# A change to a kernel

A Trainium2 kernel in raw Bass. Each change is traced through the code before it is run; then its result is given, and at the end why.

## The inputs

From the reference program:

~~~python
kernel_name = 'mk_sandwich_d1_jaxref_r8_d1d55c'
~~~

The reference program's inputs, by name, type and shape:

~~~text
L0_attn_x: float32 [4, 1024, 128]
L0_attn_W_dq: float32 [128, 32]
L0_attn_W_uq: float32 [32, 128]
L0_attn_W_dkv: float32 [128, 32]
L0_attn_W_uk: float32 [32, 128]
L0_attn_W_uv: float32 [32, 128]
L0_attn_W_o: float32 [128, 128]
L0_ffn_wqkv: float32 [2, 128, 1536]
L0_ffn_q_scale: float32 [2, 64]
L0_ffn_k_scale: float32 [2, 64]
L0_ffn_wo: float32 [2, 512, 128]
L0_ffn_ln_g: float32 [2, 128]
L0_ffn_ln_b: float32 [2, 128]
L0_ffn_w1: float32 [2, 128, 682]
L0_ffn_b1: float32 [2, 682]
L0_ffn_w2: float32 [2, 341, 128]
L0_ffn_b2: float32 [2, 128]
~~~

## The kernel

This version passes the check below. Parts that the changes do not touch are left out, as marked.

~~~python
from contextlib import ExitStack
import numpy as np
import concourse.bass as bass
from concourse import mybir
F32 = mybir.dt.float32
BF16 = mybir.dt.bfloat16
ALU = mybir.AluOpType
ACT = mybir.ActivationFunctionType
AX = mybir.AxisListType
B, S, D = 4, 1024, 128
P = 128
NT = B * S // P
TB = S // P
NCH = NT // 4
NH, DK, DC = 16, 8, 32
HG = 4
NG = NH // HG
# ... lines 18 to 21 left out
VA = DK + 1
# ... lines 23 to 26 left out
DEPTH, HEADS, DH, WIN = 2, 8, 64, 64
INNER = HEADS * DH
QK_SCALE = 8.0
KEYS = 3 * WIN
HID = int(D * 4 * 2 / 3)
HC = 114
HCS = [HC, HC, HID - 2 * HC]
# ... lines 34 to 40 left out
def load_group(sp, io, sb, b, g):
    into = sb["stack_in"][g]
    q_src = io["q_parts"][b, g].rearrange("a d j n -> (a d) (j n)").unsqueeze(1).broadcast_to((3 * DK, 3, HG * S))
    k_src = io["k_parts"][b, g].rearrange("d r j n -> (d r) (j n)").unsqueeze(0).broadcast_to((3, 3 * DK, HG * S))
    sp.dma_start(sb["qs"][0:ROWS, g, :, :], q_src).then_inc(into, 16)
    sp.dma_start(sb["ks"][0:ROWS, g, :, :], k_src).then_inc(into, 16)
    sp.dma_start(sb["qs"][ROWS:KROWS, g, :, :], io["c_zero"]).then_inc(into, 16)
    sp.dma_start(sb["vs"][g][:, 0:TB * HG * VA], sb["v_all"][:, g, bass.ts(b, TB), :].rearrange("p t a -> p (t a)")).then_inc(into, 16)
def project(nc, io, sb):
    with ExitStack() as ctx:
        def tile(name, shape, dt=F32):
            return ctx.enter_context(nc.sbuf_tensor(name, shape, dt))
        def sem(name):
            return ctx.enter_context(nc.semaphore(name))
        stats = tile("p_stats", [P, 2, 4, 6])
        mv = tile("p_mv", [P, 2, 4, 2])
        rstd = tile("p_rstd", [P, 2, 4])
        ve = tile("p_ve", [P, 2, 4])
        xn = tile("p_xn", [P, 2, 4, D])
        xnT = tile("p_xnT", [P, 2, 512])
        cT = tile("p_cT", [2 * DC, 2, 512])
        rem = tile("p_rem", [P, 2, 2, 512])
        parts = tile("p_parts", [P, 2, 2, 3, 512], BF16)
        w_given = tile("p_w_given", [2 * DC, D])
        psT = ctx.enter_context(nc.psum_tensor("p_psT", [P, 2, 512], F32))
        psC = ctx.enter_context(nc.psum_tensor("p_psC", [P, 2, 512], F32))
        psQK = ctx.enter_context(nc.psum_tensor("p_psQK", [P, 2, 512], F32))
        psV = ctx.enter_context(nc.psum_tensor("p_psV", [P, 512], F32))
        x_first, x_rest, w_in = sem("x_first"), sem("x_rest"), sem("w_in")
        stats_done, mean_done, var_done, rstd_done = sem("stats_done"), sem("mean_done"), sem("var_done"), sem("rstd_done")
        xn_done, xnT_done, xnT_copied = sem("xn_done"), sem("xnT_done"), sem("xnT_copied")
# ... lines 72 to 78 stand in the diff
        @block.sync
        def _(sp):
            sp.dma_start(sb["x"][:, 0:4, :], x_v[:, 0:4, :]).then_inc(x_first, 16)
            sp.dma_start(sb["x"][:, 4:NT, :], x_v[:, 4:NT, :]).then_inc(x_rest, 16)
            sp.dma_start(sb["ks"][ROWS:KROWS, :, :, :], io["c_sel"]).then_inc(sb["const_in"], 16)
            for dst, src in ((sb["ident_b"], io["c_ident_b"]), (sb["mask_q"], io["c_mask_q"]), (sb["mask_k"], io["c_mask_k"])):
                sp.dma_start(dst, src).then_inc(sb["const_in"], 16)
            def send(pair, par):
                c = pair * 2 + par
                sp.wait_ge(parts_done, 2 * c + 2)
                cols = slice(512 * par, 512 * par + 512)
                for a in range(3):
                    sp.dma_start(io["q_parts"][pair, :, a, :, :, cols].rearrange("g d j n -> g (d j) n"),
                                 parts[:, par, 0, a, :]).then_inc(parts_out[par], 16)
                    sp.dma_start(io["k_parts"][pair, :, :, a, :, cols].rearrange("g d j n -> (g d) j n"),
                                 parts[:, par, 1, a, :]).then_inc(parts_out[par], 16)
            send(0, 0)
            send(0, 1)
# ... lines 97 to 109 stand in the diff
                     (w_given[0:DC, :], io["W_uq"]), (w_given[DC:2 * DC, :], io["W_uk"]),
                     (sb["w_ukv"][DC:2 * DC, D:2 * D], io["W_uv"])]
            for dst, src in loads:
                act.dma_start(dst, src).then_inc(w_in, 16)
# ... lines 114 to 117 left out
            def copy_c(c, par):
                act.wait_ge(c_done, c + 1)
                ge(act, v_done, c - 1)
                act.activation(cT[:, par, :], psC[0:2 * DC, par, :], ACT.Copy).then_inc(c_copied, 1)
            def copy_v(c, par):
                act.wait_ge(v_done, c + 1)
                for g in range(NG):
                    src = psV[:, :].rearrange("p (t g j d) -> p g t j d", t=4, g=NG, j=HG)[:, g]
                    dst = sb["v_all"][:, g, bass.ts(c, 4), :].rearrange("p t (j a) -> p t j a", a=VA)[:, :, :, 0:DK]
# ... lines 127 to 143 left out
        def _(pool):
            pool.memset(sb["mhalf"], -0.5).then_inc(ones_set, 1)
            pool.memset(sb["eps"], EPS).then_inc(ones_set, 1)
            def powers(c, par):
                pool.wait_ge(mean_done, c + 1)
                ge(pool, xn_done, c - 1)
                pool.tensor_tensor(ve[:, par, :], mv[:, par, :, 1], sb["eps"][:, 0:4], ALU.add).then_inc(var_done, 1)
                pool.wait_ge(var_done, c + 1)
                pool.tensor_tensor(rstd[:, par, :], ve[:, par, :], sb["mhalf"][:, 0:4], ALU.pow).then_inc(rstd_done, 1)
            pool.wait_ge(ones_set, 3)
            powers(0, 0)
            powers(1, 1)
            with pool.Fori(1, NCH // 2) as pair:
                for par in range(2):
                    powers(pair * 2 + par, par)
        @block.vector
        def _(dve):
# ... lines 161 to 179 left out
            def cut(c, par):
                if not isinstance(c, int) or c >= 2:
                    dve.wait_ge(parts_out[par], (c - par) * (8 * 6))
                for w in range(2):
                    dve.wait_ge(qk_done, 2 * c + w + 1)
                    dve.tensor_copy(parts[:, par, w, 0, :], psQK[:, w, :]).then_inc(hi_done, 1)
                    dve.wait_ge(hi_done, 2 * c + w + 1)
                    dve.tensor_tensor(rem[:, par, w, :], psQK[:, w, :], parts[:, par, w, 0, :], ALU.subtract).then_inc(rem1_done, 1)
                    dve.wait_ge(rem1_done, 2 * c + w + 1)
                    dve.tensor_copy(parts[:, par, w, 1, :], rem[:, par, w, :]).then_inc(mid_done, 1)
                    dve.wait_ge(mid_done, 2 * c + w + 1)
                    dve.tensor_tensor(parts[:, par, w, 2, :], rem[:, par, w, :], parts[:, par, w, 1, :], ALU.subtract).then_inc(parts_done, 1)
            dve.wait_ge(x_first, 16)
            mean(0, 0)
            dve.wait_ge(w_in, 16 * 6)
# ... lines 195 to 213 left out
        def _(pe):
            pe.wait_ge(w_in, 16 * 6)
# ... lines 216 to 226 left out
            def heads(c, par):
                pe.wait_ge(c_copied, c + 1)
                ge(pe, rem1_done, 2 * c - 1)
                pe.matmul(psQK[:, 0, :], sb["w_uq"][0:DC, :], cT[0:DC, par, :], start=True, stop=True).then_inc(qk_done, 1)
                ge(pe, rem1_done, 2 * c)
                pe.matmul(psQK[:, 1, :], sb["w_ukv"][DC:2 * DC, 0:D], cT[DC:2 * DC, par, :], start=True, stop=True).then_inc(qk_done, 1)
# ... lines 233 to 236 left out
                i.then_inc(v_done, 1)
# ... lines 238 to 256 left out
def attend(nc, io, sb):
    with ExitStack() as ctx:
        def tile(name, shape, dt=F32):
            return ctx.enter_context(nc.sbuf_tensor(name, shape, dt))
        def sem(name):
            return ctx.enter_context(nc.semaphore(name))
        qs, ks, vs = sb["qs"], sb["ks"], sb["vs"]
        prob = [tile(f"a_prob{r}", [P, HG, 512]) for r in range(3)]
        oT = tile("a_oT", [P, 2, 512])
# ... lines 266 to 271 left out
        spare = tile("a_spare", [P, 6])
        psM = ctx.enter_context(nc.psum_tensor("a_psM", [P, 3, 512], F32))
        psE = ctx.enter_context(nc.psum_tensor("a_psE", [P, 3, 512], F32))
        psO = ctx.enter_context(nc.psum_tensor("a_psO", [P, 2, 512], F32))
        psOb = psO[:, :, :].bitcast(BF16)
        nm_in = [sem("nm_in_a"), sem("nm_in_b")]
        max_ready, max_read = sem("max_ready"), sem("max_read")
# ... lines 279 to 283 left out
        block = ctx.enter_context(nc.Block())
        NSTAGE = B * NG
        @block.sync
        def _(sp):
            def send_maxima(s, g, half):
# ... lines 289 to 294 stand in the diff
                    e = b * NG + g
                    send_maxima(e, g, 1)
                    send_maxima(e + 1, (g + 1) % NG, 0)
                    sp.wait_ge(av_done, e * NEG_ + NEG_ + C_AV)
                    load_group(sp, io, sb, b + 1, g)
            for g in range(NG):
                e = (B - 1) * NG + g
                send_maxima(e, g, 1)
                if g < NG - 1:
                    send_maxima(e + 1, g + 1, 0)
            for half in range(2):
                sp.wait_ge(nm_in[half], 16 * NSTAGE)
        @block.gpsimd
        def _(pool):
            for g in range(NG):
                pool.memset(vs[g][:, TB * HG * VA:], 0.0).then_inc(pad_set, 1)
        @block.tensor
        def _(pe):
# ... lines 313 to 337 left out
            def values(e, g, n):
# ... lines 339 to 345 left out
                for j in range(HG):
                    mm = pe.matmul(psO[32 * j:32 * j + 32, qc, q0:512],
                                   vs[g][:, kt * HG * VA + j * VA:kt * HG * VA + j * VA + 32],
                                   prob[n % 3][:, j, 0:512 - q0], start=(kt == 0), stop=(kt == 4 * qc + 3),
                                   skip_group_check=True)
                mm.then_inc(av_done, 1)
            def turn_maxima(s, half):
                pe.wait_ge(nm_parts, 2 * s + half + 1)
                pe.wait_ge(o_copied, 2 * s - 1 + half + C_O)
# ... lines 355 to 404 left out
        def _(act):
# ... lines 406 to 413 left out
            def copy_maxima(s, half):
                act.wait_ge(nm_T, 2 * s + half + 1)
                if not isinstance(s, int) or s > 0:
                    act.wait_ge(nm_in[half], 16 * s)
                cols = slice(512 * half, 512 * half + 512)
                act.activation(nmT[:, cols], psOb[0:NM, half, 0:512], ACT.Copy).then_inc(nm_copied, 1)
            def copy_outputs(e, qc):
                act.wait_ge(av_done, e * NEG_ + (4 if qc == 0 else NEG_) + C_AV)
                act.wait_ge(o_T, 2 * e + qc - 1 + C_T)
                act.activation(oT[:, qc, :], psO[:, qc, :], ACT.Copy).then_inc(o_copied, 1)
# ... lines 424 to 443 left out
        def _(dve):
# ... lines 445 to 455 left out
            def cut_maxima(s, half, k):
                step = s * 8 + 4 * half
                tiles = slice(4 * half, 4 * half + 4)
                part = [nmp[:, tiles, :, a].rearrange("p i j -> p (i j)") for a in range(3)]
                if k == 0:
                    upto = NM_A if half == 0 else NMU
                    dve.wait_ge(max_read, s * NMU + upto + C_MAX)
                    dve.tensor_reduce(nm[:, half, :], mx[:, 0, tiles, :, 0:half + 1].rearrange("p i j k -> p (i j) k"), AX.X, ALU.max, negate=True).then_inc(nm_step, 1)
                    return
                dve.wait_ge(nm_step, step + k)
                if k == 1:
                    ge(dve, nm_T, 2 * s + half - 1)
                    dve.tensor_copy(part[0], nm[:, half, :]).then_inc(nm_step, 1)
                if k == 2:
                    dve.tensor_tensor(nmr[:, half, :], nm[:, half, :], part[0], ALU.subtract).then_inc(nm_step, 1)
                if k == 3:
                    dve.tensor_copy(part[1], nmr[:, half, :]).then_inc(nm_step, 1)
                if k == 4:
                    dve.tensor_tensor(part[2], nmr[:, half, :], part[1], ALU.subtract).then_inc(nm_parts, 1)
            def outputs(b, e, g, qc):
# ... lines 476 to 480 left out
                dve.tensor_tensor(out, ps[:, :, :, 0:DK], rec[:, qc, :, :].unsqueeze(3).broadcast_to((P, 4, HG, DK)), ALU.mult).then_inc(o_read, 1)
# ... lines 482 to 504 left out
def pipelined(eng, n, ring, steps):
    deepest = max(lag for lag, _ in steps)
    first = -(-(deepest + ring) // ring) * ring
    last = n // ring * ring
    def slot(s, place, whole):
        for lag, fn in steps:
            if whole or 0 <= s - lag < n:
                fn(s - lag, (place - lag) % ring)
    first = min(first, last)
    for s in range(first):
        slot(s, s % ring, False)
    if first < last:
        with eng.Fori(first // ring, last // ring) as k:
            for r in range(ring):
                slot(k * ring + r, r, True)
    for s in range(last, n + deepest):
        slot(s, s % ring, False)
def at_least(eng, sem, base, t, k):
# ... lines 523 to 528 stand in the diff
            return ctx.enter_context(nc.sbuf_tensor(name, shape, dt))
        def sem(name):
            return ctx.enter_context(nc.semaphore("m_" + name))
# ... lines 532 to 537 left out
        an = tile("m_an", [P, 2, 4, D])
        psT = ctx.enter_context(nc.psum_tensor("m_psT", [P, 2, 512], F32))
        psA = ctx.enter_context(nc.psum_tensor("m_psA", [P, 4, 512], F32))
        w_in, o_staged, oT_done, oT_copied, a_done = sem("w_in"), sem("o_staged"), sem("oT_done"), sem("oT_copied"), sem("a_done")
# ... lines 542 to 544 left out
        rstd_done = [sem("rstd_a"), sem("rstd_x")]
        an_done, x1_done, xf_done = sem("an_done"), sem("x1_done"), sem("xf_done")
        block = ctx.enter_context(nc.Block())
# ... lines 548 to 553 stand in the diff
            def turn(c, r):
                at_least(pe, o_staged, 0, c, 1)
                at_least(pe, oT_copied, 0, c, -1)
                p = r % 2
                for t in range(4):
                    i = pe.transpose(psT[:, p, t * P:(t + 1) * P], oc[:, p, t, :], sb["ident"])
                i.then_inc(oT_done, 1)
            def project_out(c, r):
                at_least(pe, oT_copied, 0, c, 1)
                at_least(pe, an_done, 0, c, -3)
                for t in range(4):
                    i = pe.matmul(psA[:, r, t * P:(t + 1) * P], ocT[:, r % 2, t, :], sb["w_o"], start=True, stop=True)
                i.then_inc(a_done, 1)
            pipelined(pe, NCH, 4, [(0, turn), (0, project_out)])
        @block.scalar
        def _(act):
            def copy(c, r):
                at_least(act, oT_done, 0, c, 1)
                at_least(act, a_done, 0, c, -1)
                act.activation(ocT[:, r % 2, :, :].rearrange("p t c -> p (t c)"), psT[:, r % 2, :], ACT.Copy).then_inc(oT_copied, 1)
            pipelined(act, NCH, 4, [(0, copy)])
        @block.gpsimd
        def _(pool):
            def powers(w):
                def fn(c, r):
                    p = r % 2
                    at_least(pool, mean_done[w], 0, c, 1)
                    pool.tensor_tensor(ve[:, w, p, :], mv[:, w, p, :, 1], sb["eps"][:, 0:4], ALU.add).then_inc(var_done[w], 1)
                    at_least(pool, var_done[w], 0, c, 1)
                    pool.tensor_tensor(rstd[:, w, p, :], ve[:, w, p, :], sb["mhalf"][:, 0:4], ALU.pow).then_inc(rstd_done[w], 1)
                return fn
            pipelined(pool, NCH, 4, [(0, powers(0)), (1, powers(1))])
        @block.vector
        def _(dve):
            def stage(c, r):
                at_least(dve, oT_done, 0, c, -1)
                dve.tensor_copy(oc[:, r % 2, :, :], sb["o_tok"][:, bass.ts(c, 4), :]).then_inc(o_staged, 1)
# ... lines 591 to 614 left out
            def layers_input(c, r):
                p = r % 2
                at_least(dve, rstd_done[1], 0, c, 1)
                for t in range(4):
                    i = dve.tensor_scalar(sb["xf"][:, c * 4 + t, :], sb["x"][:, c * 4 + t, :], mv[:, 1, p, t, 0:1],
                                          rstd[:, 1, p, t:t + 1], ALU.subtract, ALU.mult)
                i.then_inc(xf_done, 1)
            pipelined(dve, NCH, 4, [(0, stage), (1, moments_a), (3, layers_input), (2, residual)])
def window(nc, io, sb, layer):
    base = layer * NT
    with ExitStack() as ctx:
        def tile(name, shape, dt=F32):
# ... lines 627 to 634 stand in the diff
        sq = tile("w_sq", [P, 2 * INNER])
        ss, ssm, rn = tile("w_ss", [P, 2, 16]), tile("w_ssm", [P, 2, 16]), tile("w_rn", [P, 2, 16])
        raw = tile("w_raw", [P, 2, 2 * INNER])
        t1, t2 = tile("w_t1", [P, 2 * INNER]), tile("w_t2", [P, 2 * INNER])
        rot = tile("w_rot", [P, 2, 2 * INNER])
        qT, kT = tile("w_qT", [P, 2, 4, P]), tile("w_kT", [P, 2, 4, KEYS])
        v = [tile(f"w_v{r}", [P, INNER]) for r in range(4)]
        vb = [tile(f"w_vb{r}", [P, INNER]) for r in range(4)]
        nmx, bias = tile("w_nmx", [P, 2, HEADS]), tile("w_bias", [P, 2, HEADS])
# ... lines 644 to 646 left out
        oT = tile("w_oT", [P, 4, P])
        psQK = ctx.enter_context(nc.psum_tensor("w_psQK", [P, 2, 512], F32))
        psV = ctx.enter_context(nc.psum_tensor("w_psV", [P, 512], F32))
# ... lines 650 to 656 stand in the diff
        qk_done, v_done, sq_done, ss_done, ssm_done, rn_done = (sem(x) for x in ("qk_done", "v_done", "sq_done", "ss_done", "ssm_done", "rn_done"))
        v_copied, raw_done, t1_done, t2_done, rot_done, unit_done = (sem(x) for x in ("v_copied", "raw_done", "t1_done", "t2_done", "rot_done", "unit_done"))
        qkT_done, qT_copied, kT_copied, prev_copied = sem("qkT_done"), sem("qT_copied"), sem("kT_copied"), sem("prev_copied")
# ... lines 660 to 663 left out
        block = ctx.enter_context(nc.Block())
        def halves(eng, s, t, k):
            if isinstance(t, int) and 2 * t + k <= 0:
                return
            eng.wait_ge(s, base * 2 + t * 2 + k)
        def slots(eng, slot):
            for s in range(8):
                slot(s, s % 4, False)
            with eng.Fori(2, NT // 4 - 1) as k:
                for r in range(4):
                    slot(k * 4 + r, r, True)
            for s in range(NT - 4, NT + 4):
# ... lines 676 to 686 stand in the diff
            def spread_v(t, r):
                at_least(sp, v_copied, base, t, 1)
                halves(sp, av_done, t, -4)
# ... lines 690 to 696 stand in the diff
                p = r % 2
                pe.wait_ge(xc_in[p], (base + t - p) * 8 + 16)
                at_least(pe, pT_copied[0], base, t, -4)
                at_least(pe, hT_copied, base, t, 0)
                pe.transpose(psT[:, 0, 0:P], xc[:, p, :], sb["ident"]).then_inc(xT_done, 1)
            def project_qk(t, r, w):
                if w == 0:
# ... lines 704 to 713 stand in the diff
                at_least(pe, pT_copied[1], base, t, -1)
                for w in range(2):
                    for c in range(4):
                        i = pe.transpose(psT[:, w, c * P:(c + 1) * P], rot[:, r % 2, w * INNER + c * P:w * INNER + (c + 1) * P], sb["ident"])
                i.then_inc(qkT_done, 1)
            def scores(t, r, w):
# ... lines 720 to 725 left out
                pe.matmul(psS[:, w, :].rearrange("p (c k) -> p c k", c=4), sb["ident_b"],
                          sb["mask_w"][:, t % TB, :].unsqueeze(1).broadcast_to((P, 4, P)), start=True, stop=False, skip_group_check=True)
# ... lines 728 to 744 left out
            def values(t, r, b):
                at_least(pe, pT_copied[b], base, t, 1)
                if b == 0:
                    at_least(pe, xf_done, base, t, 0)
                    pe.wait_ge(vb_in[r], (base + t - r) * 8 + 32)
                    if not isinstance(t, int) or t > 0:
                        rb = (r - 1) % 4
                        pe.wait_ge(vb_in[rb], (base + t - 1 - rb) * 8 + 32)
                for u, src in ((0, vb[r]), (1, v[r])):
                    for i4 in range(4):
                        h = 4 * b + i4
                        c, w = h // 2, h % 2
                        i = pe.matmul(psO[DH * w:DH * w + DH, c * P + WIN * u:c * P + WIN * (u + 1)], src[:, h * DH:(h + 1) * DH],
                                      pT[:, b, i4, WIN * u:WIN * (u + 1)], start=True, stop=True, skip_group_check=True)
                i.then_inc(av_done, 1)
# ... lines 760 to 766 stand in the diff
                    return whole or 0 <= t < NT
                r2, r3 = (r - 2) % 4, (r - 3) % 4
# ... lines 769 to 785 left out
                    values(s - 3, r3, 0)
                if runs(s + 2):
# ... lines 788 to 794 stand in the diff
        @block.scalar
        def _(act):
            def copy_hT(t, r):
                p = r % 2
                at_least(act, xT_done, base, t, 1)
                at_least(act, v_done, base, t, -1)
                at_least(act, carried, base, t, 0)
                act.activation(hT[0:WIN, p, 0:P], psT[0:WIN, 0, 0:P], ACT.Copy)
                act.activation(hT[WIN:P, p, 1:P + 1], psT[WIN:P, 0, 0:P], ACT.Copy).then_inc(hT_copied, 1)
            def copy_raw(t, r):
                halves(act, qk_done, t, 2)
                for used in (t1_done, t2_done):
                    at_least(act, used, base, t, -1)
                act.activation(raw[:, r % 2, :].rearrange("p (w n) -> p w n", w=2), psQK[:, :, :], ACT.Copy).then_inc(raw_done, 1)
# ... lines 809 to 812 left out
            def copy_v(t, r):
# ... lines 814 to 817 left out
                act.activation(v[r][:, :], psV[:, :], ACT.Copy).then_inc(v_copied, 1)
# ... lines 819 to 821 left out
            def exps(t, r, w):
                p = r % 2
                halves(act, bias_done, t, w + 1)
                for c in range(4):
                    n = 4 * w + c
                    i = act.activation(prob[:, p, w, c, :], psS[:, w, c * P:(c + 1) * P], ACT.Exp,
                                       bias=bias[:, p, n:n + 1], scale=QK_SCALE, accum_out=den[:, p, n:n + 1])
# ... lines 829 to 833 left out
            def copy_oT(t, r):
                halves(act, av_done, t, 2)
                at_least(act, y_done, base, t, 0)
                act.activation(oT[:, :, :], psO[:, :].rearrange("p (c n) -> p c n", c=4), ACT.Copy).then_inc(oT_copied, 1)
# ... lines 838 to 858 left out
            act.wait_ge(zeroed, layer * 3 + 3)
# ... lines 860 to 863 left out
        def _(pool):
            def rotate(t, r):
                at_least(pool, raw_done, base, t, 1)
                at_least(pool, rot_done, base, t, 0)
                out, src = (x.rearrange("p (w h u d) -> p w h u d", w=2, h=HEADS, u=2) for x in (t2[:, :], raw[:, r % 2, :]))
                for half in range(2):
                    for w in range(2):
                        tab = sin[:, t % TB, w, half * 32:half * 32 + 32].unsqueeze(1).broadcast_to((P, HEADS, 32))
                        i = pool.tensor_tensor(out[:, w, :, half, :], src[:, w, :, 1 - half, :], tab, ALU.mult)
                i.then_inc(t2_done, 1)
                at_least(pool, t1_done, base, t, 1)
                at_least(pool, t2_done, base, t, 1)
                at_least(pool, qkT_done, base, t, -1)
                pool.tensor_tensor(rot[:, r % 2, :], t1[:, :], t2[:, :], ALU.add).then_inc(rot_done, 1)
            def norms(t, r):
                p = r % 2
                at_least(pool, ssm_done, base, t, 1)
                at_least(pool, unit_done, base, t, -1)
                pool.tensor_tensor(rn[:, p, :], ssm[:, p, :], sb["mhalf"][:, 0:16], ALU.pow).then_inc(rn_done, 1)
            pool.wait_ge(tables, layer * 6 + 6)
            pipelined(pool, NT, 4, [(0, rotate), (0, norms)])
        @block.vector
        def _(dve):
# ... lines 887 to 900 stand in the diff
                p = r % 2
                at_least(dve, hT_copied, base, t, 0)
                at_least(dve, v_done, base, t, -1)
                dve.tensor_scalar(hT[WIN:P, p, 0:1], hT[WIN:P, 1 - p, P:P + 1], sb["carry"][WIN:P, bass.ds(t % TB, 1)], None,
                                  ALU.mult).then_inc(carried, 1)
            def sums(t, r):
                at_least(dve, sq_done, base, t, 1)
                dve.tensor_reduce(ss[:, r % 2, :], sq[:, :].rearrange("p (h d) -> p h d", d=DH), AX.X, ALU.add).then_inc(ss_done, 1)
# ... lines 909 to 911 left out
            def cosines(t, r):
                at_least(dve, raw_done, base, t, 1)
                at_least(dve, rot_done, base, t, 0)
                dve.tensor_tensor(t1[:, :].rearrange("p (w h d) -> p w h d", w=2, d=DH), raw[:, r % 2, :].rearrange("p (w h d) -> p w h d", w=2, d=DH),
                                  cos[:, t % TB, :, :].unsqueeze(2).broadcast_to((P, 2, HEADS, DH)), ALU.mult).then_inc(t1_done, 1)
            def normalise(t, r):
# ... lines 918 to 921 left out
                dve.tensor_tensor(both, both, rn[:, p, :].unsqueeze(2).broadcast_to((P, 16, DH)), ALU.mult).then_inc(unit_done, 1)
# ... lines 923 to 929 left out
            def maxima(t, r, w):
# ... lines 931 to 936 left out
                dve.tensor_scalar(bias[:, p, ns], nmx[:, p, ns], -QK_SCALE, None, ALU.mult).then_inc(bias_done, 1)
# ... lines 938 to 941 left out
            def divide(t, r):
# ... lines 943 to 947 left out
                dve.tensor_tensor(pr, pr, rden[:, p, :].unsqueeze(2).broadcast_to((P, HEADS, P)), ALU.mult).then_inc(prob_done, 1)
            def residual(t, r):
                at_least(dve, y_done, base, t, 1)
                dve.tensor_tensor(sb["xf"][:, t, :], sb["xf"][:, t, :], psO[:, 0:P], ALU.add).then_inc(xf_done, 1)
# ... lines 952 to 975 left out
            carry(0, 0)
            carry(1, 1)
            slots(dve, slot)
def mlp(nc, io, sb, layer):
    base = layer * NCH
    with ExitStack() as ctx:
        def tile(name, shape, dt=F32):
# ... lines 983 to 993 stand in the diff
        gate, act_t = tile("f_gate", [HC, 3, 512]), tile("f_act", [HC, 2, 3, 512])
        last = tile("f_last", [P, NCH + 1, WIN])
        psH = ctx.enter_context(nc.psum_tensor("f_psH", [P, 2, 512], F32))
# ... lines 997 to 1003 stand in the diff
        block = ctx.enter_context(nc.Block())
        def units(eng, s, c, k, per=3):
# ... lines 1006 to 1028 stand in the diff
            def shift_half(c, r):
                p = r % 2
                at_least(pe, hn_done, base, c, -1)
                out = psH[:, p, 0:4 * WIN].rearrange("p (t d) -> p t d", t=4)
                pe.matmul(out, shift[:, :], sb["xf"][:, bass.ts(c, 4), WIN:D], start=True, stop=False, skip_group_check=True)
                pe.matmul(out[:, 0, :], carry[:, :], last[:, c, :], start=False, stop=False, skip_group_check=True)
                pe.matmul(out[:, 1:4, :], carry[:, :], sb["xf"][:, bass.ds(c * 4, 3), WIN:D], start=False, stop=True, skip_group_check=True).then_inc(shifted, 1)
# ... lines 1036 to 1061 left out
            pe.wait_ge(w_in, (layer + 1) * LOADS)
            pe.wait_ge(last_set, (layer + 1) * 3)
            pipelined(pe, NCH, 2, [(0, shift_half), (3, down), (1, turn), (2, up)])
        @block.gpsimd
        def _(pool):
            def powers(c, r):
                p = r % 2
                at_least(pool, mean_done, base, c, 1)
                pool.tensor_tensor(ve[:, p, :], mv[:, p, :, 1], sb["eps"][:, 0:4], ALU.add).then_inc(var_done, 1)
                at_least(pool, var_done, base, c, 1)
                pool.tensor_tensor(rstd[:, p, :], ve[:, p, :], sb["mhalf"][:, 0:4], ALU.pow).then_inc(rstd_done, 1)
            pipelined(pool, NCH, 2, [(0, powers)])
        @block.scalar
        def _(act):
            act.wait_ge(w_in, (layer + 1) * LOADS)
            def affine(c, r):
                at_least(act, hnT_done, base, c, 1)
                units(act, u_done, c, -6, 6)
                act.activation(hT[:, r % 2, :], psT[:, :], ACT.Identity, scale=lg[:, 0:1], bias=lb[:, 0:1]).then_inc(hT_done, 1)
            def gelu(c, r):
                for m in range(3):
                    M = HCS[m]
                    units(act, u_done, c, 2 * m + 1, 6)
                    units(act, act_done, c, m - 2)
                    act.activation(gate[0:M, m, :], psU[0:M, (2 * m) % 3, :], ACT.Gelu, bias=b1[0:M, 1, m:m + 1]).then_inc(gate_done, 1)
            pipelined(act, NCH, 2, [(1, affine), (2, gelu)])
        @block.vector
        def _(dve):
# ... lines 1090 to 1109 left out
            def gated(c, r):
                p = r % 2
                for m in range(3):
# ... lines 1113 to 1117 left out
                    dve.scalar_tensor_tensor(out=act_t[0:M, p, m, :], in0=psU[0:M, (2 * m + 1) % 3, :], scalar=b1[0:M, 0, m:m + 1],
                                             in1=gate[0:M, m, :], op0=ALU.add, op1=ALU.mult).then_inc(act_done, 1)
            def residual(c, r):
# ... lines 1121 to 1124 left out
                dve.tensor_tensor(xs, xs, b2[:, :].unsqueeze(1).broadcast_to((P, 4, D)), ALU.add).then_inc(xf_done, 1)
            dve.memset(last[:, :, :], 0.0).then_inc(last_set, 1)
            dve.wait_ge(last_set, layer * 3 + 1)
            src = sb["xf"].rearrange("p (b u t) n -> p b u t n", b=B, u=2)[:, :, 0, 3, WIN:D]
            dst = last[:, 0:NCH, :].rearrange("p (b u) n -> p b u n", u=2)[:, :, 1, :]
            dve.tensor_copy(dst, src).then_inc(last_set, 2)
            dve.wait_ge(w_in, (layer + 1) * LOADS)
            pipelined(dve, NCH, 2, [(3, residual), (0, statistics), (2, gated), (0, norm)])
def last_norm(nc, io, sb):
    with ExitStack() as ctx:
        def tile(name, shape, dt=F32):
            return ctx.enter_context(nc.sbuf_tensor(name, shape, dt))
        def sem(name):
            return ctx.enter_context(nc.semaphore("l_" + name))
# ... lines 1139 to 1143 left out
        block = ctx.enter_context(nc.Block())
        out_v = io["out"].rearrange("b (t p) c -> p (b t) c", p=P)
        @block.sync
        def _(sp):
            with sp.Fori(0, NCH // 2) as pair:
                for p in range(2):
                    c = pair * 2 + p
                    sp.wait_ge(y_done, c + 1)
                    sp.dma_start(out_v[:, bass.ts(c, 4), :], y[:, p, :, :]).then_inc(y_out[p], 16)
            for p in range(2):
                sp.wait_ge(y_out[p], 16 * (NCH // 2))
        @block.gpsimd
        def _(pool):
            def powers(c, r):
                p = r % 2
                at_least(pool, mean_done, 0, c, 1)
                pool.tensor_tensor(ve[:, p, :], mv[:, p, :, 1], sb["eps"][:, 0:4], ALU.add).then_inc(var_done, 1)
                at_least(pool, var_done, 0, c, 1)
                pool.tensor_tensor(rstd[:, p, :], ve[:, p, :], sb["mhalf"][:, 0:4], ALU.pow).then_inc(rstd_done, 1)
            pipelined(pool, NCH, 2, [(0, powers)])
        @block.vector
        def _(dve):
            def moments(c, r):
                p = r % 2
                for t in range(4):
                    i = dve.bn_stats(stats[:, p, t, :], sb["xf"][:, c * 4 + t, :])
                i.then_inc(stats_done, 1)
                at_least(dve, stats_done, 0, c, 1)
                carry_wait(dve, sb)
                for t in range(4):
                    i = dve.bn_aggr(mv[:, p, t, :], stats[:, p, t, :])
                i.then_inc(mean_done, 1)
            def finish(c, r):
                p = r % 2
                at_least(dve, rstd_done, 0, c, 1)
                for t in range(4):
                    i = dve.tensor_scalar(yn[:, p, t, :], sb["xf"][:, c * 4 + t, :], mv[:, p, t, 0:1], rstd[:, p, t:t + 1], ALU.subtract, ALU.mult)
                i.then_inc(yn_done, 1)
                at_least(dve, yn_done, 0, c, 1)
                if not isinstance(c, int) or c >= 2:
                    dve.wait_ge(y_out[p], (c - p) * 8)
                dve.tensor_tensor(y[:, p, :, :], yn[:, p, :, :], sb["x"][:, bass.ts(c, 4), :], ALU.add).then_inc(y_done, 1)
            pipelined(dve, NCH, 2, [(0, moments), (1, finish)])
def latent_attention_and_window_layers(nc, io):
    io["q_parts"] = nc.dram_tensor("q_parts", (B, NG, 3, DK, HG, S), BF16).ap()
    io["k_parts"] = nc.dram_tensor("k_parts", (B, NG, DK, 3, HG, S), BF16).ap()
    with ExitStack() as ctx:
        def tile(name, shape, dt=F32):
            return ctx.enter_context(nc.sbuf_tensor(name, shape, dt))
        sb = {
            "x": tile("x_sb", [P, NT, D])[:, :, :],
            "ident": tile("ident", [P, P])[:, :],
            "ident_b": tile("ident_b", [P, P], BF16)[:, :],
            "mhalf": tile("mhalf", [P, 16])[:, :],
            "eps": tile("eps", [P, 16])[:, :],
# ... lines 1199 to 1204 stand in the diff
                return first.enter_context(nc.sbuf_tensor(name, shape, dt))[:]
            sb["mask_q"] = early("mask_q", [P, P], BF16)
            sb["mask_k"] = early("mask_k", [P, P], BF16)
# ... lines 1208 to 1225 stand in the diff
        last_norm(nc, io, sb)
def constants():
    bf, f = mybir.dt.np(BF16), np.float32
# ... lines 1229 to 1246 left out
    half = np.arange(0, DH, 2, dtype=f)
# ... lines 1248 to 1253 left out
    cos, sin = np.cos(freqs).astype(f), np.sin(freqs).astype(f)
# ... lines 1255 to 1264 left out
def kernel(**inputs):
# ... lines 1266 to 1269 left out
    arrays, io = {}, {}
    given = {short: np.ascontiguousarray(inputs[name]) for short, name in _INS.items()}
    for short, a in {**given, **constants()}.items():
        arrays["in_" + short] = a
        io[short] = nc.dram_tensor("in_" + short, a.shape, mybir.dt.from_np(a.dtype), kind="ExternalInput").ap()
    io["out"] = nc.dram_tensor("out_x", (B, S, D), F32, kind="ExternalOutput").ap()
    latent_attention_and_window_layers(nc, io)
    return run(nc, [arrays], core_ids=[0]).results[0]["out_x"]
~~~

## The check

Each version is built for the chip and then run in the instruction-level simulator with its race detector on. The run must end, and the outputs must be finite and agree with the reference within bounds. A version can fail by a data race, a semaphore race, a deadlock, NaN or inf, wrong values, a read of memory that it has not written, or a refusal by the build. The simulator fills memory that was never written with NaN and refuses most reads of bytes that still belong to an earlier tile.

## Change 1, to the kernel above

~~~diff
--- before.py
+++ after.py
@@ -72,7 +72,7 @@
         c_done, c_copied = sem("c_done"), sem("c_copied")
         qk_done, v_done, v_copied = sem("qk_done"), sem("v_done"), sem("v_copied")
         hi_done, rem1_done, mid_done, parts_done = sem("hi_done"), sem("rem1_done"), sem("mid_done"), sem("parts_done")
-        parts_out = [sem("parts_out0"), sem("parts_out1")]
+        parts_out = sb["parts_out"]
         ones_set, w_turned = sem("ones_set"), sem("w_turned")
         block = ctx.enter_context(nc.Block())
         x_v = io["x"].rearrange("b (t p) c -> p (b t) c", p=P)
@@ -97,13 +97,10 @@
             for par in range(2):
                 sp.wait_ge(parts_out[par], 16 * 6)
             sp.wait_ge(v_copied, 2)
-            for g in range(NG):
-                load_group(sp, io, sb, 0, g)
+            load_group(sp, io, sb, 0, 0)
             with sp.Fori(1, NCH // 2) as pair:
                 for par in range(2):
                     send(pair, par)
-            for par in range(2):
-                sp.wait_ge(parts_out[par], 16 * 6 * (NCH // 2))
         @block.scalar
         def _(act):
             loads = [(sb["ident"], io["c_ident"]), (sb["w_down"][:, 0:DC], io["W_dq"]), (sb["w_down"][:, DC:2 * DC], io["W_dkv"]),
@@ -289,6 +286,10 @@
                 sp.wait_ge(nm_copied, 2 * s + half + 1)
                 cols = slice(512 * half, 512 * half + 512)
                 sp.dma_start(qs[ROWS:ROWS + NM, g, :, cols], nmT[:, cols].unsqueeze(1).broadcast_to((NM, HG, 512))).then_inc(nm_in[half], 16)
+            for g in range(1, NG):
+                load_group(sp, io, sb, 0, g)
+            for par in range(2):
+                sp.wait_ge(sb["parts_out"][par], 16 * 6 * (NCH // 2))
             send_maxima(0, 0, 0)
             with sp.Fori(0, B - 1) as b:
                 for g in range(NG):
@@ -523,6 +524,31 @@
     if isinstance(t, int) and t + k <= 0:
         return
     eng.wait_ge(sem, base + t + k)
+WINDOW_LOADS = 16 * (4 + 4 * DEPTH)
+def load_window_weights(sp, io, sb):
+    loads = [(sb["cos"], io["c_cos"]), (sb["sin"], io["c_sin"]), (sb["mask_w"], io["c_mask_w"]), (sb["carry"], io["c_carry"])]
+    for l in range(DEPTH):
+        loads += [(sb["wqkv"][:, l * 3 * INNER:(l + 1) * 3 * INNER], io["wqkv"][l]),
+                  (sb["wo"][:, l * 4 * D:(l + 1) * 4 * D].rearrange("p (c n) -> p c n", n=D), io["wo"][l].rearrange("(c p) n -> p c n", p=P))]
+        loads += [(sb["scales"][:, l, w, :], io[name][l:l + 1, :].broadcast_to((P, DH))) for w, name in ((0, "q_scale"), (1, "k_scale"))]
+    for dst, src in loads:
+        sp.dma_start(dst, src).then_inc(sb["w_in"], 16)
+def load_mlp_weights(nc, sp, io, sb, layer):
+    w_in, w2, b1 = sb["f_in"], sb["w2"], sb["b1"]
+    sp.dma_start(sb["w1"], io["w1"][layer]).then_inc(w_in, 16)
+    w2_l = io["w2"][layer]
+    sp.dma_start(w2[:, 0:2, :], w2_l[0:2 * HC, :].rearrange("(c p) n -> p c n", p=HC)).then_inc(w_in, 16)
+    sp.dma_start(w2[0:HCS[2], 2, :], w2_l[2 * HC:HID, :]).then_inc(w_in, 16)
+    b1_l = io["b1"][layer].rearrange("(w n) -> w n", w=2)
+    with nc.allow_non_contiguous_dma("a bias to a partition each"):
+        for w in range(2):
+            for c in range(3):
+                sp.dma_start(b1[0:HCS[c], w, c:c + 1], b1_l[w, c * HC:c * HC + HCS[c]].unsqueeze(1)).then_inc(w_in, 16)
+        sp.dma_start(sb["lg"], io["ln_g"][layer].unsqueeze(1)).then_inc(w_in, 16)
+        sp.dma_start(sb["lb"], io["ln_b"][layer].unsqueeze(1)).then_inc(w_in, 16)
+    sp.dma_start(sb["b2"], io["b2"][bass.ds(layer, 1), :].broadcast_to((P, D))).then_inc(w_in, 16)
+    sp.dma_start(sb["shift"], io["c_shift"]).then_inc(w_in, 16)
+    sp.dma_start(sb["carry_m"], io["c_carry_m"]).then_inc(w_in, 16)
 def mix(nc, io, sb):
     with ExitStack() as ctx:
         def tile(name, shape, dt=F32):
@@ -548,6 +574,7 @@
         @block.sync
         def _(sp):
             sp.dma_start(sb["w_o"], io["W_o"]).then_inc(w_in, 16)
+            load_window_weights(sp, io, sb)
         @block.tensor
         def _(pe):
             pe.wait_ge(w_in, 16)
@@ -627,8 +654,7 @@
             return ctx.enter_context(nc.sbuf_tensor(name, shape, dt))
         def sem(name):
             return ctx.enter_context(nc.semaphore("w_" + name))
-        wqkv, wo = tile("w_wqkv", [P, 3 * INNER]), tile("w_wo", [P, 4, D])
-        scales = tile("w_scales", [P, 2, DH])
+        wqkv, wo = sb["wqkv"], sb["wo"]
         cos, sin = tile("w_cos", [P, TB, 2, DH]), tile("w_sin", [P, TB, 2, DH])
         xc = tile("w_xc", [P, 2, D])
         hT = tile("w_hT", [P, 2, P + 1])
@@ -650,7 +676,7 @@
         psT = ctx.enter_context(nc.psum_tensor("w_psT", [P, 2, 512], F32))
         psS = ctx.enter_context(nc.psum_tensor("w_psS", [P, 2, 512], F32))
         psO = ctx.enter_context(nc.psum_tensor("w_psO", [P, 512], F32))
-        w_in, tables, zeroed = sem("w_in"), sem("tables"), sem("zeroed")
+        w_in, tables, zeroed = sb["w_in"], sem("tables"), sem("zeroed")
         xc_in = [sem("xc_in0"), sem("xc_in1")]
         vb_in = [sem(f"vb_in{r}") for r in range(4)]
         xT_done, hT_copied, carried = sem("xT_done"), sem("hT_copied"), sem("carried")
@@ -676,11 +702,6 @@
                 slot(s, s % 4, False)
         @block.sync
         def _(sp):
-            loads = [(wqkv[:, :], io["wqkv"][layer]), (wo[:, :, :], io["wo"][layer].rearrange("(c p) n -> p c n", p=P)),
-                     (cos[:, :, :, :], io["c_cos"]), (sin[:, :, :, :], io["c_sin"]), (sb["mask_w"], io["c_mask_w"]), (sb["carry"], io["c_carry"])]
-            loads += [(scales[:, w, :], io[name][bass.ds(layer, 1), :].broadcast_to((P, DH))) for w, name in ((0, "q_scale"), (1, "k_scale"))]
-            for dst, src in loads:
-                sp.dma_start(dst, src).then_inc(w_in, 16)
             def load_x(t, r):
                 at_least(sp, xT_done, base, t, -1)
                 sp.dma_start(xc[:, r % 2, :], sb["xf"][:, t, :]).then_inc(xc_in[r % 2], 16)
@@ -690,7 +711,10 @@
                 sp.dma_start(vb[r][0:WIN, :], v[r][0:WIN, :]).then_inc(vb_in[r], 16)
                 sp.dma_start(vb[(r + 1) % 4][WIN:P, :], v[r][WIN:P, :]).then_inc(vb_in[r], 16)
             sp.wait_ge(zeroed, layer * 3 + 3)
-            pipelined(sp, NT, 4, [(0, load_x), (2, spread_v)])
+            for t in range(2):
+                load_x(t, t)
+            load_mlp_weights(nc, sp, io, sb, layer)
+            pipelined(sp, NT, 4, [(0, lambda t, r: None if isinstance(t, int) and t < 2 else load_x(t, r)), (2, spread_v)])
         @block.tensor
         def _(pe):
             def turn_x(t, r):
@@ -704,10 +728,10 @@
                     at_least(pe, hT_copied, base, t, 1)
                     at_least(pe, carried, base, t, 1)
                     at_least(pe, raw_done, base, t, 0)
-                pe.matmul(psQK[:, w, :], hT[:, r % 2, 0:P], wqkv[:, w * INNER:(w + 1) * INNER], start=True, stop=True).then_inc(qk_done, 1)
+                pe.matmul(psQK[:, w, :], hT[:, r % 2, 0:P], wqkv[:, bass.ds(layer * (3 * INNER) + w * INNER, INNER)], start=True, stop=True).then_inc(qk_done, 1)
             def project_v(t, r):
                 at_least(pe, v_copied, base, t, 0)
-                pe.matmul(psV[:, :], hT[:, r % 2, 0:P], wqkv[:, 2 * INNER:3 * INNER], start=True, stop=True).then_inc(v_done, 1)
+                pe.matmul(psV[:, :], hT[:, r % 2, 0:P], wqkv[:, bass.ds(layer * (3 * INNER) + 2 * INNER, INNER)], start=True, stop=True).then_inc(v_done, 1)
             def turn_qk(t, r):
                 at_least(pe, unit_done, base, t, 1)
                 at_least(pe, hT_copied, base, t, 4 if not isinstance(t, int) else min(4, NT - t))
@@ -760,7 +784,7 @@
             def out(t, r):
                 at_least(pe, oT_copied, base, t, 1)
                 for c in range(4):
-                    i = pe.matmul(psO[:, 0:P], oT[:, c, :], wo[:, c, :], start=(c == 0), stop=(c == 3), skip_group_check=True)
+                    i = pe.matmul(psO[:, 0:P], oT[:, c, :], wo[:, bass.ds(layer * (4 * D) + c * D, D)], start=(c == 0), stop=(c == 3), skip_group_check=True)
                 i.then_inc(y_done, 1)
             def slot(s, r, whole):
                 def runs(t):
@@ -788,7 +812,7 @@
                     turn_x(s + 2, (r + 2) % 4)
                 if runs(s - 3):
                     values(s - 3, r3, 1)
-            pe.wait_ge(w_in, (layer + 1) * (8 * 16))
+            pe.wait_ge(w_in, WINDOW_LOADS)
             turn_x(0, 0)
             turn_x(1, 1)
             slots(pe, slot)
@@ -887,14 +911,14 @@
             dve.memset(hT[WIN:P, 1, P:P + 1], 0.0).then_inc(zeroed, 1)
             dve.memset(kT[:, 1, :, :], 0.0).then_inc(zeroed, 1)
             dve.memset(vb[0][WIN:P, :], 0.0).then_inc(zeroed, 1)
-            dve.wait_ge(w_in, (layer + 1) * (8 * 16))
+            dve.wait_ge(w_in, WINDOW_LOADS)
             for w in range(2):
-                sc = scales[:, w, :].unsqueeze(1).broadcast_to((P, TB, DH))
-                dve.tensor_tensor(cos[:, :, w, :], cos[:, :, w, :], sc, ALU.mult).then_inc(tables, 1)
+                sc = sb["scales"][:, bass.ds(layer, 1), w, :].broadcast_to((P, TB, DH))
+                dve.tensor_tensor(cos[:, :, w, :], sb["cos"][:, :, w, :], sc, ALU.mult).then_inc(tables, 1)
                 for half in range(2):
-                    sc = scales[:, w, 32 - 32 * half:64 - 32 * half].unsqueeze(1).broadcast_to((P, TB, 32))
-                    part = sin[:, :, w, 32 * half:32 * half + 32]
-                    dve.tensor_tensor(part, part, sc, ALU.mult).then_inc(tables, 1)
+                    sc = sb["scales"][:, bass.ds(layer, 1), w, 32 - 32 * half:64 - 32 * half].broadcast_to((P, TB, 32))
+                    part = slice(32 * half, 32 * half + 32)
+                    dve.tensor_tensor(sin[:, :, w, part], sb["sin"][:, :, w, part], sc, ALU.mult).then_inc(tables, 1)
             dve.wait_ge(zeroed, layer * 3 + 3)
             dve.wait_ge(tables, layer * 6 + 6)
             def carry(t, r):
@@ -983,11 +1007,7 @@
             return ctx.enter_context(nc.sbuf_tensor(name, shape, dt))
         def sem(name):
             return ctx.enter_context(nc.semaphore("f_" + name))
-        w1, w2 = tile("f_w1", [P, 2 * HID]), tile("f_w2", [HC, 3, D])
-        b1 = tile("f_b1", [HC, 2, 3])
-        b2 = tile("f_b2", [P, D])
-        lg, lb = tile("f_lg", [P, 1]), tile("f_lb", [P, 1])
-        shift, carry = tile("f_shift", [P, P]), tile("f_carry", [P, P])
+        w1, w2, b1, b2, lg, lb, shift, carry = (sb[x] for x in ("w1", "w2", "b1", "b2", "lg", "lb", "shift", "carry_m"))
         stats, mv = tile("f_stats", [P, 2, 4, 2, 6]), tile("f_mv", [P, 2, 4, 2])
         ve, rstd = tile("f_ve", [P, 2, 4]), tile("f_rstd", [P, 2, 4])
         hn, hT = tile("f_hn", [P, 2, 4, D]), tile("f_hT", [P, 2, 512])
@@ -997,7 +1017,7 @@
         psT = ctx.enter_context(nc.psum_tensor("f_psT", [P, 512], F32))
         psU = ctx.enter_context(nc.psum_tensor("f_psU", [P, 3, 512], F32))
         psY = ctx.enter_context(nc.psum_tensor("f_psY", [P, 2, 512], F32))
-        w_in, last_set = sem("w_in"), sem("last_set")
+        w_in, last_set = sb["f_in"], sem("last_set")
         shifted, stats_done, mean_done, var_done, rstd_done = (sem(x) for x in ("shifted", "stats_done", "mean_done", "var_done", "rstd_done"))
         hn_done, hnT_done, hT_done, u_done, gate_done, act_done = (sem(x) for x in ("hn_done", "hnT_done", "hT_done", "u_done", "gate_done", "act_done"))
         y_done, y_added, xf_done = sem("y_done"), sem("y_added"), sem("xf_done")
@@ -1006,23 +1026,6 @@
             if isinstance(c, int) and per * c + k <= 0:
                 return
             eng.wait_ge(s, base * per + c * per + k)
-        @block.sync
-        def _(sp):
-            ly = bass.ds(layer, 1)
-            sp.dma_start(w1[:, :], io["w1"][layer]).then_inc(w_in, 16)
-            w2_l = io["w2"][layer]
-            sp.dma_start(w2[:, 0:2, :], w2_l[0:2 * HC, :].rearrange("(c p) n -> p c n", p=HC)).then_inc(w_in, 16)
-            sp.dma_start(w2[0:HCS[2], 2, :], w2_l[2 * HC:HID, :]).then_inc(w_in, 16)
-            b1_l = io["b1"][layer].rearrange("(w n) -> w n", w=2)
-            with nc.allow_non_contiguous_dma("a bias to a partition each"):
-                for w in range(2):
-                    for c in range(3):
-                        sp.dma_start(b1[0:HCS[c], w, c:c + 1], b1_l[w, c * HC:c * HC + HCS[c]].unsqueeze(1)).then_inc(w_in, 16)
-                sp.dma_start(lg[:, :], io["ln_g"][layer].unsqueeze(1)).then_inc(w_in, 16)
-                sp.dma_start(lb[:, :], io["ln_b"][layer].unsqueeze(1)).then_inc(w_in, 16)
-            sp.dma_start(b2[:, :], io["b2"][ly, :].broadcast_to((P, D))).then_inc(w_in, 16)
-            sp.dma_start(shift[:, :], io["c_shift"]).then_inc(w_in, 16)
-            sp.dma_start(carry[:, :], io["c_carry_m"]).then_inc(w_in, 16)
         LOADS = 16 * 14
         @block.tensor
         def _(pe):
@@ -1199,6 +1202,8 @@
             "spare": tile("spare", [P, 1])[:, :],
             "carry": tile("carry", [P, TB])[:, :],
             "xf": tile("xf_sb", [P, NT, D])[:, :, :],
+            "o_tok": tile("o_tok", [P, NT, D])[:, :, :],
+            "w_o": tile("w_o", [P, D])[:, :],
         }
         with ExitStack() as first:
             def early(name, shape, dt=F32):
@@ -1208,18 +1213,25 @@
             sb["w_down"] = early("w_down", [P, 2 * DC])
             sb["w_uq"] = early("w_uq", [DC, D])
             sb["w_ukv"] = early("w_ukv", [2 * DC, 2 * D])
-            sb["w_o"] = early("w_o", [P, D])
             sb["v_all"] = early("v_all", [P, NG, NT, HG * VA])
             sb["qs"] = early("a_qs", [KROWS, NG, HG, S], BF16)
             sb["ks"] = early("a_ks", [KROWS, NG, HG, S], BF16)
             sb["vs"] = [early(f"a_vs{g}", [P, TB * HG * VA + VPAD]) for g in range(NG)]
             sb["const_in"] = ctx.enter_context(nc.semaphore("const_in"))
+            sb["parts_out"] = [ctx.enter_context(nc.semaphore(f"parts_out{par}")) for par in range(2)]
             sb["stack_in"] = [ctx.enter_context(nc.semaphore(f"stack_in{g}")) for g in range(NG)]
             project(nc, io, sb)
-            sb["o_tok"] = early("o_tok", [P, NT, D])
             attend(nc, io, sb)
-            mix(nc, io, sb)
         sb["mask_w"] = tile("mask_w", [P, TB, P], BF16)[:, :, :]
+        sb["wqkv"], sb["wo"] = tile("w_wqkv", [P, DEPTH * 3 * INNER])[:, :], tile("w_wo", [P, DEPTH * 4 * D])[:, :]
+        sb["scales"] = tile("w_scales", [P, DEPTH, 2, DH])[:, :, :, :]
+        sb["cos"], sb["sin"] = tile("cos_given", [P, TB, 2, DH])[:, :, :, :], tile("sin_given", [P, TB, 2, DH])[:, :, :, :]
+        sb["w_in"], sb["f_in"] = ctx.enter_context(nc.semaphore("w_w_in")), ctx.enter_context(nc.semaphore("f_w_in"))
+        sb["w1"], sb["w2"] = tile("f_w1", [P, 2 * HID])[:, :], tile("f_w2", [HC, 3, D])[:, :, :]
+        sb["b1"], sb["b2"] = tile("f_b1", [HC, 2, 3])[:, :, :], tile("f_b2", [P, D])[:, :]
+        sb["lg"], sb["lb"] = tile("f_lg", [P, 1])[:, :], tile("f_lb", [P, 1])[:, :]
+        sb["shift"], sb["carry_m"] = tile("f_shift", [P, P])[:, :], tile("f_carry", [P, P])[:, :]
+        mix(nc, io, sb)
         with nc.Fori(0, DEPTH) as layer:
             window(nc, io, sb, layer)
             mlp(nc, io, sb, layer)
~~~

### Trace

1. The diff in order.
 - `project`: `parts_out` comes from `sb`. SP loads only group 0 of batch 0, and the closing waits for 16*6*4 = 384 are gone.
 - `attend`, SP: loads of groups 1..3, then waits for 384 on both `parts_out`, then `send_maxima(0, 0, 0)`.
 - New `load_window_weights` (semaphore `w_in`), called in `mix`, and `load_mlp_weights` (semaphore `f_in`), called in `window`.
 - `window`: `wqkv`, `wo` and `scales` hold both layers and are indexed by `layer`; `cos`/`sin` are computed from `sb["cos"]`/`sb["sin"]`; waits become `WINDOW_LOADS`; the first two `load_x` calls are hoisted.
 - `mlp`: weight tiles come from `sb`, and the SP block is gone.
 - Top level: `o_tok` and `w_o` move to the outer stack ahead of the early tiles, `mix` runs after the early stack closes, and new persistent tiles appear.

2. Group 0 in `project`. Before the load SP waits `parts_out[par]` >= 96 (six DMAs of chunk 0 and of chunk 1) and `v_copied` >= 2. Batch 0 is token tiles 0..7, which are chunks 0 and 1. So `q_parts[0]`, `k_parts[0]` and the `v_all` columns are complete for group 0, and for groups 1..3 loaded later in `attend`. `v_all` itself is an early tile and outlives both blocks.

3. DRAM for batches 1..3. `load_group(sp, io, sb, b + 1, g)` stands after `sp.wait_ge(sb["parts_out"][par], 16 * 6 * (NCH // 2))` on the same queue. Chunks 2..7 have therefore landed before any read. That is a full count, 4 sends of 96 each, so no partial increments can satisfy it.

4. SBUF life of `parts`. The final sends read `parts[:, par, w, a, :]`. `parts` belongs to the ExitStack of `project`, which closes right after the block. Previously SP waited for 384 inside that block. Now SP issues send(3, 1), the block ends, and the DMAs may still be reading. The Trainium skill (DMA: Bandwidth & Descriptors) gives the completion semaphore as the ordering a kernel author has; for these DMAs, issued from SP, a block end or a queue position is not completion. Question: which `attend` tiles land on those bytes, and who writes them before the SP wait has an effect?

5. Addresses relative to the end of the early tiles, per partition. `p_stats` 2*4*6*4 = 192, `p_mv` 64, `p_rstd` 32, `p_ve` 32: 320. `p_xn` 4096 gives 4416, `p_xnT` gives 8512, `p_cT` 12608, `p_rem` 8192 gives 20800. `p_parts` is 2*2*3*512*2 = 12288, so it covers 20800..33088. Parity 0 is 20800..26944 and parity 1 is 26944..33088.

6. `attend` before the change began after `o_tok` (16384 bytes). With `o_tok` now allocated earlier, `a_prob0..2` begin at the same base as `p_stats`: 3 * 8192 = 24576, and `a_oT` reaches 28672. The tiles of lines 266 to 271 come next, and those lines are left out. From use, they must include `mx`, `nm`, `nmr`, `nmp`, `nmT`, `rec`. The first of them start at 28672, inside parity 1 of `parts`, with 4416 bytes of overlap left.
 The printed uses suggest small sizes: `nm` 2*16 fp32 = 128 bytes, `nmp` under 1 KiB, `nmT` 1024 columns of 2 bytes. Their sum seems to fit largely inside the overlap. This assumes stack-like reuse of addresses.

7. Are the large tiles safe? `prob` overlaps parity 0 at 20800..24576. It is written by exponentials that need the maxima rows in `qs`, delivered by `nm_in`. SP sends those after its `parts_out` wait, so `prob` appears ordered, with the exact wait left out. `a_oT` is written after `av_done`, which depends on `prob`, so it is ordered too.

8. Are the small tiles safe? Chain for stage 0: PE needs `stack_in[0]`, whose load was issued in `project` before sends 2..7. PE fills `psM`, and DVE reduces to `mx`. `cut_maxima` then writes `nm[:, half, :]` after `max_read`, then `nmp` and `nmr`; PE turns them; ACT writes `nmT` and increments `nm_copied`. Only then does `send_maxima(0, 0, 0)` matter: it waits `nm_copied`, and it is SP, not DVE or ACT, that has waited for `parts_out`. None of the printed waits of DVE, PE or ACT on this chain (`max_read`, `nm_step`, `nm_parts`, `nm_T`) depends on `parts_out` reaching 384. For s = 0, ACT even skips the `nm_in` wait.

9. The conflicting pair, with numbers. For chunk 7, par 1, SP waits `parts_done` >= 16 and issues six DMAs. The w = 0, a = 1 piece is 27968..28992, a = 2 is 28992..30016, and the w = 1 pieces are 30016..33088. DVE's first writes of the maxima tiles from 28672 on meet these reads with no semaphore between. The last `parts_out[1]` value DVE needed in `project` was for c = 7: (7-1)*48 = 288, which covers chunks 1, 3 and 5 only. Chunk 7's own reads are unordered. The fixed cost of a DMA is about 2 us by the skill, so real overlap is plausible as well.

10. Window loads. Four common loads plus 4 per layer are 12, and `WINDOW_LOADS` = 192. DVE and PE both wait for it, and Pool follows through `tables`. Layer 1 finds 192 still reached. Slices: layer 1, w = 1 gives 1536 + 512 = 2048..2560, within 3072; `wo` gives 512 + 384 .. 1024. `scales[:, ds(layer,1), w, :]` is (P, 1, 64), broadcast to (P, 8, 64). Destinations reuse early bytes only after `attend` has finished, with its `nm_in` waits and consumed `stack_in` loads.

11. MLP loads: 3 + 6 + 2 + 3 = 14, matching `LOADS` = 224. The tiles are persistent. Layer 1's loads overwrite them in `window`, after the block of `mlp` layer 0 is over. `pipelined` has 8 leading static slots, so the lambda skips t = 0 and 1 as ints, and `load_x` runs once per tile. t = 0 and 1 need no `xT_done`, so no cycle arises.

12. Space. Persistent tiles are about 50 KiB plus 33 KiB new, and the window tiles are near 79 KiB: about 161 KiB against 208. During `attend` the total is essentially unchanged. No refusal is in sight.

13. Weighing. Semaphore counts, indices and weight lifetimes close. What stays open is the reuse of `p_parts` by the small tiles of `attend` while the last sends still read it. The moved SP wait protects `prob` and the DRAM reads, but not the maxima tiles written before it has any effect on DVE or ACT. The exact layout rests on omitted declarations, but any tile there starts inside the range. The forecast is a data race early in `attend`.

Verdict before the run: it fails with a data race (chance of passing: 30 in 100).

### Result

The version failed with a data race.

~~~text
RaceCondition: Single-core race (core 0)
WRITE(a_spare) without proper synchronization with prior op READ(p_parts) that updates parts_out1 to 352, but this WRITE only waited on parts_out1 >= 288. The prior op is SDMA packets on HWDGE queue of SP (qSPDynamicHW) engines 0,1,2,3,4,5,6,7,8,9,10,11,12,13,14,15 (#54 on engine 0).
Prior Instruction I-165 :  SP DMACopy out=[dt.bfloat16@k_parts_set:R[SP_tmp_163][[12288, 32], [1024, 4], [1, 512]], R64[SP_bcreg1_lo:SP_bcreg1_hi]] in=[dt.bfloat16@p_parts_set+5120:[[6144, 128], [1, 1], [1, 512]], R64[SP_bcreg1_lo:SP_bcreg1_hi]] queue=qSPDynamicHW mode=Copy oob_is_err=True cce_op=AluOpType.bypass single_packet=False ant_dge_precooked=False  update:S[parts_out1]+=16
Current Instruction I-11279 : DVE Memset out=[dt.float32@a_spare_set:[[6, 128], [1, 1]]] mode=Const constant=0  update:S[max_read]+=3
~~~

## Trying a fix

Step 9 found it: `a_spare` is the tile, 288 the writing DVE's last wait, and 352 = 288 + 4 * 16 chunk 7's fourth send, `k_parts` with a = 1. `p_parts` must outlive `project`; restoring the closing waits would give up the overlap.

~~~diff
--- before.py
+++ after.py
@@ -61,5 +61,5 @@
         cT = tile("p_cT", [2 * DC, 2, 512])
         rem = tile("p_rem", [P, 2, 2, 512])
-        parts = tile("p_parts", [P, 2, 2, 3, 512], BF16)
+        parts = sb["parts"]
         w_given = tile("p_w_given", [2 * DC, D])
         psT = ctx.enter_context(nc.psum_tensor("p_psT", [P, 2, 512], F32))
@@ -1218,4 +1218,5 @@
             sb["ks"] = early("a_ks", [KROWS, NG, HG, S], BF16)
             sb["vs"] = [early(f"a_vs{g}", [P, TB * HG * VA + VPAD]) for g in range(NG)]
+            sb["parts"] = early("p_parts", [P, 2, 2, 3, 512], BF16)
             sb["const_in"] = ctx.enter_context(nc.semaphore("const_in"))
             sb["parts_out"] = [ctx.enter_context(nc.semaphore(f"parts_out{par}")) for par in range(2)]
~~~

No tile of `attend` can now land on `p_parts`, and SP waits for 384 on both semaphores before the early stack closes. During `attend` the cost is 12288 bytes per partition, about 186000 in all against 208 KiB, if `a_spare` is likely the last tile there. The hoisted window and MLP loads have not yet been reached by a run, so a second fault there is the main risk. Chance of passing: 79 in 100.

The patched version passed the check.

The run confirms that `p_parts` kept in the early stack closes the race and that the rest of the change passes; the patched version was not run on a chip. It cures the fault and keeps the whole change, at 12288 bytes per partition held through `attend`. The words "`p_parts` must outlive `project`" are too strict: a wait for 384 in every engine that writes the reused bytes would order those writes as well. The forecast's 186000 also rests on the left-out `VPAD`; the pass shows only that everything fits.

## Why change 1 failed

The deciding rule is on the Trainium skill's DMA page: only a full completion count shows that a DMA is done, so a compute engine may write the bytes of an SP DMA's source tile again only behind a wait that has seen that count, or the full count of a later DMA on the same queue and the same SDMA engines. In the earlier passing kernel SP's wait for 384 stood inside `project`, before its block ended.

A chip could be harmed (not run): a late read would send zeros into `k_parts`, from the reported memset alone in place of two bf16 values per partition. Whether the memset overtakes the DMA is a matter of timing.

The trace in hindsight. Steps 4 and 9 decided it: the tile's scope ends before its reads do, and DVE's last count falls short of chunk 7.

Step 9 names another write than the reported one: "DVE's first writes of the maxima tiles". Whether those race as well, the run does not show. The reported write is a memset of a tile whose declaration is printed, while the memset's own line is left out. Its increment of `max_read` by 3 suggests an opening memset, likely ahead of the stage 0 chain of step 8.

Step 6 rested on left-out declarations and assumed stack-like reuse; the first run settles that reuse for the reported tile. Step 7 leaned on an unseen wait for `prob`, and neither run tests it: the patched version removes the overlap with `p_parts` for every tile of `attend`.

To carry over. When a wait for DMA completion moves from one allocation scope into the next, check that every later write to the bytes of the DMA's source tile, opening memsets included, is ordered behind that wait. Keeping the tile allocated past the wait is one way, where the later writers follow the wait.
